# Perceiver block: cross-attention, holographic self-attention and a modulated feed-forward

A Trainium2 kernel in raw Bass, and a series of changes to it. Each change is traced through the code, then its result is given.

The kernel runs as a sequence of blocks in which SP, Pool, DVE, ACT and PE each execute their own instruction stream, ordered by counting semaphores. In `cross_attention` a turn is one tile of four batches and sixteen steps: PE scores two steps ahead, DVE finds peaks and normalises, ACT takes exponentials and copies transposed weights out of PSUM. Once per batch `mix` writes one half of `mix_ps`, `round_mixed` on ACT makes its high part and `store_mixed` on DVE the low part. During the next turn `project` multiplies the finished tile by the output weights into `out_ps`, spread over several steps by `shares`. DVE then adds the result to `x1`, and ACT and DVE keep the row moments for the following blocks.

## The inputs

The reference program's inputs, by name, type and shape:

~~~text
x: float32 [64, 32, 512]
ctx_512: float32 [64, 257, 128]
L0_xattn_Wq: float32 [2048, 512]
L0_xattn_w_kc_q: float32 [16, 128, 384]
L0_xattn_w_kc_kv: float32 [16, 128, 128]
L0_xattn_W_qr: float32 [16, 384, 64]
L0_xattn_W_kr: float32 [16, 128, 64]
L0_xattn_Wo: float32 [512, 2048]
L0_attn_basis_q: float32 [64, 512]
L0_attn_phase_q: float32 [512, 64]
L0_attn_amp_q: float32 [512, 64]
L0_attn_basis_k: float32 [64, 512]
L0_attn_phase_k: float32 [512, 64]
L0_attn_amp_k: float32 [512, 64]
L0_attn_basis_v: float32 [64, 512]
L0_attn_phase_v: float32 [512, 64]
L0_attn_amp_v: float32 [512, 64]
L0_attn_basis_o: float32 [64, 512]
L0_attn_phase_o: float32 [512, 64]
L0_attn_amp_o: float32 [512, 64]
L0_ffn_amp_w: float32 [512, 512]
L0_ffn_amp_b: float32 [512]
L0_ffn_ph_w: float32 [512, 512]
L0_ffn_ph_b: float32 [512]
L0_ffn_ent_w: float32 [2, 512, 2048]
L0_ffn_ent_b: float32 [2, 2048]
L0_ffn_ent_pw: float32 [2, 2048, 512]
L0_ffn_ent_pb: float32 [2, 512]
L0_ffn_path_w: float32 [2, 2, 512, 512]
L0_ffn_path_b: float32 [2, 2, 512]
L0_ffn_phase: float32 [2, 2, 512]
L0_ffn_ln3_g: float32 [2, 512]
L0_ffn_ln3_b: float32 [2, 512]
L0_ffn_ln4_g: float32 [2, 512]
L0_ffn_ln4_b: float32 [2, 512]
~~~

## The kernel

This version passes the check below. Parts that the changes do not touch are left out, as marked.

~~~python
from contextlib import ExitStack
import numpy as np
import concourse.bass as bass
from concourse import mybir
ALU = mybir.AluOpType
ACT = mybir.ActivationFunctionType
F32 = mybir.dt.float32
F32R = mybir.dt.float32r
AX_X = mybir.AxisListType.X
P = 128
B, S, D = 64, 32, 512
L, DC = 257, 128
H, K = 16, 128
DQ, R = 384, 64
HARM, HD = 64, 32
FE = 2048
TILES = B * S // P
BT = P // S
CD, CQ, CF = D // P, DQ // P, FE // P
SG = 8
NSG = S // SG
HG = 4
EPS = 1e-5
PI = float(np.pi)
W_Q, W_KCQ, W_QR, W_QR2, W_KR, W_KV, W_O, W_ALL = np.cumsum([0, D, DQ, CQ * R, CQ * R, P, P, D]).tolist()
def wait(engine, sem, value):
    if isinstance(value, int) and value <= 0:
        return
    engine.wait_ge(sem, value)
def repeat(engine, count, body):
    body(0)
    with engine.Fori(1, count) as i:
        body(i)
# ... lines 34 to 37 left out
def low_part(nc, low, value, high):
    return nc.vector.tensor_tensor(low, value, high.bitcast(F32), ALU.subtract)
class Chain:
    def __init__(self, engine, sem, per_turn=0):
        self.engine, self.sem, self.per_turn, self.base, self.n = engine, sem, per_turn, 0, 0
# ... lines 43 to 50 left out
def normalise_input(nc, x, x_t, ident, eps):
    with ExitStack() as ctx:
        sb = lambda n, s: ctx.enter_context(nc.sbuf_tensor(n, s, F32))
        sem = lambda n: ctx.enter_context(nc.semaphore(n))
# ... lines 55 to 59 left out
        flipped = ctx.enter_context(nc.psum_tensor("a_flipped", [P, 2, D], F32))
# ... lines 61 to 66 left out
        def _(sp):
            def body(i):
                for u in range(4):
                    wait(sp, normed, 4 * i + u - 3)
                    sp.dma_start(xin[:, u], x_tiles[bass.ds(4 * i + u, 1)].rearrange("t p d -> p (t d)")).then_inc(x_loaded[u], 16)
            repeat(sp, TILES // 4, body)
        @block.vector
        def _(dve):
            chain = Chain(dve, chained, 5)
            def body(i):
                chain.turn(i)
                for u in range(4):
                    dve.wait_ge(x_loaded[u], 16 * (i + 1))
                    chain(nc.vector.tensor_reduce(total[:, u:u + 1], xin[:, u], AX_X, ALU.add))
                nc.vector.tensor_scalar(neg_mean[:], total[:], -1.0 / D, None, ALU.mult).then_inc(centred, 1)
                dve.wait_ge(rooted, i + 1)
                chain(nc.vector.reciprocal(rstd[:], deviation[:]))
                for u in range(4):
                    wait(dve, turned, 4 * i + u - 3)
                    nc.vector.tensor_scalar(xn[:, u], xin[:, u], neg_mean[:, u:u + 1], rstd[:, u:u + 1], ALU.add,
                                            ALU.mult).then_inc(normed, 1)
                dve.wait_ge(normed, 4 * i + 4)
            repeat(dve, TILES // 4, body)
        @block.tensor
        def _(pe):
            def body(i):
                for u in range(4):
                    pe.wait_ge(normed, 4 * i + u + 1)
                    wait(pe, stored, 4 * i + u - 1)
                    for c in range(CD):
                        last = nc.tensor.transpose(flipped[:, u % 2, c * P:(c + 1) * P], xn[:, u, c * P:(c + 1) * P], ident[:])
                    last.then_inc(turned, 1)
            repeat(pe, TILES // 4, body)
        @block.scalar
        def _(act):
            def body(i):
                act.wait_ge(centred, i + 1)
                for u in range(4):
                    wait(act, squared, 4 * i + u)
                    nc.scalar.activation(scratch[:], xin[:, u], ACT.Square, bias=neg_mean[:, u:u + 1],
                                         accum_out=squares[:, u:u + 1]).then_inc(squared, 1)
                act.wait_ge(squared, 4 * i + 4)
                nc.scalar.activation(deviation[:], squares[:], ACT.Sqrt, bias=eps[:], scale=1.0 / D).then_inc(rooted, 1)
                for u in range(4):
                    act.wait_ge(turned, 4 * i + u + 1)
                    nc.scalar.activation(
                        x_t[:, :, :, bass.ds((4 * i + u) * BT, BT)].rearrange("p c s b -> p c b s"),
                        flipped[:, u % 2].rearrange("p (c b s) -> p c b s", c=CD, b=BT), ACT.Copy).then_inc(stored, 1)
            repeat(act, TILES // 4, body)
def query_path(nc, packed, rope_q, x_t, w_vo_dram, q_dram):
    with ExitStack() as ctx:
        sb = lambda n, s: ctx.enter_context(nc.sbuf_tensor(n, s, F32))
        sem = lambda n: ctx.enter_context(nc.semaphore(n))
# ... lines 120 to 128 left out
        ps = ctx.enter_context(nc.psum_tensor("b_ps", [P, 8, D], F32))
# ... lines 130 to 138 left out
        STEPS = HG * NSG
        TURNS = H // HG
        LAST = TURNS * STEPS
# ... lines 142 to 144 left out
        def a_count(i, hh, g):
            return (NSG + 1) * (HG * i + hh) + g + 1
        @block.sync
        def _(sp):
            def load(i, hh):
                wait(sp, qc_done, NSG * (HG * (i - 1) + hh + 1))
                sp.dma_start(w[:, hh], packed[bass.ds(HG * i + hh, 1)].rearrange("h p n -> p (h n)")).then_inc(w_loaded[hh], 16)
# ... lines 152 to 155 left out
            def store_weights(i, hh):
                sp.wait_ge(a_stored, a_count(i, hh, NSG))
                sp.dma_start(w_vo_dram[:, bass.ds(HG * i + hh, 1)].rearrange("p h n -> p (h n)"), w_vo[:, hh % 2]).then_inc(w_vo_out[hh % 2], 16)
# ... lines 159 to 182 left out
            def body(i):
                for hh, g, m in turn_steps:
                    n = STEPS * i + m
                    if g == 0:
                        pool.wait_ge(w_loaded[hh], 16 * (i + 1))
                    wait(pool, rot_ready, n - 1)
                    rotated(nc.gpsimd, sin_part[:, m % 2], hh, g, W_QR2, 1).then_inc(sin_ready, 1)
# ... lines 190 to 202 left out
            def body(i):
                first = isinstance(i, int)
                for hh, g, m in turn_steps:
                    n = STEPS * i + m
                    if g == 0:
                        dve.wait_ge(w_loaded[hh], 16 * (i + 1))
                    wait(dve, m_done, n - 1)
                    rotated(nc.vector, rot[:, m % 2], hh, g, W_QR, 0).then_inc(cos_ready, 1)
                    if m or not first:
                        store_m(n - 1, (m - 1) % 2)
                    dve.wait_ge(sin_ready, n + 1)
                    dve.wait_ge(cos_ready, n + 1)
                    nc.vector.tensor_tensor(rot[:, m % 2], rot[:, m % 2], sin_part[:, m % 2], ALU.add).then_inc(rot_ready, 1)
                    if m >= 3 or not first:
                        if (m - 3) % (STEPS // 2) == 0 and not (first and m == 3):
                            wait(dve, staged_out[(m - 3) // (STEPS // 2)], 16 * i)
                        store_qc(n - 3, m - 3)
# ... lines 220 to 260 left out
            def body(i):
                first = isinstance(i, int)
                for hh, g, m in turn_steps:
                    n = STEPS * i + m
                    project_query(i, hh, g)
                    product_m(n, m, hh)
                    if g == NSG - 1:
                        output_weight(i, hh)
                    if m >= 2 or not first:
                        carry_query(n - 2, m - 2)
                    if m >= 1 or not first:
                        reduce_query(n - 1, m - 1, i)
# ... lines 273 to 277 left out
        def _(act):
            def store_qr(n, m):
                act.wait_ge(qr_done, n + 1)
                wait(act, qc_done, n - 1)
                nc.scalar.activation(qr_sb[:, m % 2], ps[0:R, 4 + m % 2], ACT.Copy).then_inc(qr_stored, 1)
            def body(i):
                first = isinstance(i, int)
                for hh, g, m in turn_steps:
                    n = STEPS * i + m
                    act.wait_ge(a_done, a_count(i, hh, g))
                    wait(act, qr_done, n - 1)
                    nc.scalar.activation(q_sb[:, m % 2], ps[:, (hh + g) % 2], ACT.Copy).then_inc(a_stored, 1)
                    if g == NSG - 1:
                        act.wait_ge(a_done, a_count(i, hh, NSG))
                        if hh >= 2 or not first:
                            act.wait_ge(w_vo_out[hh % 2], 16 * (2 * i + hh // 2))
                        nc.scalar.activation(w_vo[:, hh % 2], ps[:, (hh + NSG) % 2], ACT.Copy).then_inc(a_stored, 1)
                    if m >= 1 or not first:
                        store_qr(n - 1, m - 1)
            repeat(act, TURNS, body)
            store_qr(LAST - 1, STEPS - 1)
def cross_attention(nc, cache_t, rope_kv, x, q_dram, w_vo_dram, x1, stat, ident):
    with ExitStack() as ctx:
        sb = lambda n, s, dtype=F32: ctx.enter_context(nc.sbuf_tensor(n, s, dtype))
        pair = lambda n, s: [sb(f"{n}_{part}", s, F32R) for part in ("high", "low")]
        sem = lambda n: ctx.enter_context(nc.semaphore(n))
        CH = H // HG
        STEPS = BT * CH
        table = sb("c_table", [P, 2, L])
        raw = sb("c_raw", [P, BT, L])
        swapped = sb("c_swapped", [P, BT, L])
        part = sb("c_part", [P, 2, L])
        kv_t = sb("c_kv_t", [P, BT, L])
        kv = sb("c_kv", [P, BT, 2, P])
        kv_end = sb("c_kv_end", [1, BT, P])
        q = sb("c_q", [P, BT, H * S])
        peak = sb("c_peak", [P, 4])
        total = sb("c_total", [P, 4])
        inverse = sb("c_inverse", [P, 4])
        e = sb("c_e", [P, 4, L])
        e_t = sb("c_e_t", [P, 2, 2, H * S])
        e_t_end = sb("c_e_t_end", [1, 2, H * S])
        mixed = pair("c_mixed", [P, H, BT, S])
        w_vo = pair("c_w_vo", [P, H, D])
        w_vo_raw = sb("c_w_vo_raw", [P, 4, D])
        scratch = sb("c_scratch", [P, D])
        row_sum, neg_mean, squares = (sb(f"c_{n}", [P, 1]) for n in ("row_sum", "neg_mean", "squares"))
        sc_ps = ctx.enter_context(nc.psum_tensor("c_sc_ps", [P, 2, D], F32))
        et_ps = ctx.enter_context(nc.psum_tensor("c_et_ps", [P, 2, D], F32))
        mix_ps = ctx.enter_context(nc.psum_tensor("c_mix_ps", [P, 2, D], F32))
        out_ps = ctx.enter_context(nc.psum_tensor("c_out_ps", [P, D], F32))
        kv_ps = ctx.enter_context(nc.psum_tensor("c_kv_ps", [P, D], F32))
        table_loaded, x_loaded = sem("c_table_loaded"), sem("c_x_loaded")
        q_loaded = [sem(f"c_q_loaded{u}") for u in range(BT)]
        raw_loaded = [sem(f"c_raw_loaded{u}") for u in range(BT)]
        rotated_, kv_turned, kv_stored, pool_chained = sem("c_rotated"), sem("c_kv_turned"), sem("c_kv_stored"), sem("c_pool_chained")
        scored, peaked, exped, normed = sem("c_scored"), sem("c_peaked"), sem("c_exped"), sem("c_normed")
        turned, et_stored, mix_done, mix_stored = sem("c_turned"), sem("c_et_stored"), sem("c_mix_done"), sem("c_mix_stored")
        out_done, out_free, dve_chained = sem("c_out_done"), sem("c_out_free"), sem("c_dve_chained")
        w_vo_loaded, w_vo_rounded, w_vo_split, mix_rounded = (
            sem(f"c_{n}") for n in ("w_vo_loaded", "w_vo_rounded", "w_vo_split", "mix_rounded"))
        centred, squared, kept = sem("c_centred"), sem("c_squared"), sem("c_kept")
        CHUNKS = B * CH
        block = ctx.enter_context(nc.Block())
        q_in = q_dram.rearrange("b d h s -> b d (h s)")
        @block.sync
        def _(sp):
            sp.dma_start(table[:], rope_kv).then_inc(table_loaded, 16)
            def body(i):
                for u in range(BT):
                    b = BT * i + u
                    if isinstance(i, int):
                        wait(sp, w_vo_split, u)
                        sp.dma_start(w_vo_raw[:], w_vo_dram[:, 4 * u:4 * u + 4]).then_inc(w_vo_loaded, 16)
                    wait(sp, rotated_, b - BT + 1)
                    at = bass.ds(b, 1)
                    sp.dma_start(raw[:, u], cache_t[at].rearrange("b d l -> d (b l)")).then_inc(raw_loaded[u], 16)
                    half = DC // 2
                    for lo, hi in ((0, half), (half, 0)):
                        sp.dma_start(swapped[lo:lo + half, u], cache_t[at, hi:hi + half].rearrange("b d l -> d (b l)")).then_inc(raw_loaded[u], 16)
                    wait(sp, scored, CH * (b - BT + 1))
                    sp.dma_start(q[:, u], q_in[at].rearrange("b d x -> d (b x)")).then_inc(q_loaded[u], 16)
                    if isinstance(i, int) and u == 0:
                        sp.dma_start(x1[:], x.rearrange("(t p) d -> p t d", p=P)).then_inc(x_loaded, 16)
            repeat(sp, TILES, body)
        @block.gpsimd
        def _(pool):
            pool.wait_ge(table_loaded, 16)
            def body(i):
                for u in range(BT):
                    b = BT * i + u
                    pool.wait_ge(raw_loaded[u], 48 * (i + 1))
                    nc.gpsimd.tensor_tensor(part[:, 0], raw[:, u], table[:, 0], ALU.mult).then_inc(pool_chained, 1)
                    nc.gpsimd.tensor_tensor(part[:, 1], swapped[:, u], table[:, 1], ALU.mult).then_inc(pool_chained, 1)
                    pool.wait_ge(pool_chained, 2 * b + 2)
                    wait(pool, scored, CH * (b - BT + 1))
                    wait(pool, kv_turned, b - BT + 1)
                    nc.gpsimd.tensor_tensor(kv_t[:, u], part[:, 0], part[:, 1], ALU.add).then_inc(rotated_, 1)
                    pool.wait_ge(rotated_, b + 1)
            repeat(pool, TILES, body)
        @block.vector
        def _(dve):
            def find_peak(n, j):
                dve.wait_ge(scored, n + 1)
                wait(dve, exped, n - 3)
                nc.vector.tensor_reduce(peak[:, j % 4:j % 4 + 1], sc_ps[:, j % 2, 0:L], AX_X, ALU.max,
                                        negate=True).then_inc(peaked, 1)
            def normalise(n, j):
                k = j % 4
                dve.wait_ge(exped, n + 1)
                nc.vector.reciprocal(inverse[:, k:k + 1], total[:, k:k + 1]).then_inc(dve_chained, 1)
                dve.wait_ge(dve_chained, n + 1)
                nc.vector.tensor_scalar(e[:, k], e[:, k], inverse[:, k:k + 1], None, ALU.mult).then_inc(normed, 1)
            def store_mixed(t, u):
                dve.wait_ge(mix_rounded, BT * t + u + 1)
                low_part(nc, mixed[1][:, :, u], mix_ps[:, u % 2].rearrange("p (h s) -> p h s", h=H), mixed[0][:, :, u]).then_inc(mix_stored, 1)
            def add_out(t):
                dve.wait_ge(out_done, t + 1)
                row = x1[:, bass.ds(t, 1)].rearrange("p t d -> p (t d)")
                nc.vector.scalar_tensor_tensor(row, out_ps[:], 1.0, row, ALU.mult, ALU.add, accum_out=row_sum[:]).then_inc(out_free, 1)
                dve.wait_ge(out_free, t + 2)
                nc.vector.tensor_scalar(neg_mean[:], row_sum[:], -1.0 / D, None, ALU.mult).then_inc(centred, 1)
            def keep_moments(t):
                dve.wait_ge(squared, t + 1)
                nc.vector.tensor_copy(stat[:, 0, bass.ds(t, 1)], neg_mean[:])
                nc.vector.tensor_copy(stat[:, 1, bass.ds(t, 1)], squares[:]).then_inc(kept, 1)
            def body(i):
                first = isinstance(i, int)
                for j in range(STEPS):
                    n = STEPS * i + j
                    find_peak(n, j)
                    if j or not first:
                        normalise(n - 1, j - 1)
                    if j in stores:
                        back, u = stores[j]
                        if not (first and back):
                            store_mixed(i - back, u)
                    if j == 13 and not first:
                        add_out(i - 1)
                    if j == 15 and not first:
                        keep_moments(i - 1)
            stores = {13: (0, 0), 14: (0, 1), 1: (1, 2), 5: (1, 3)}
            dve.wait_ge(x_loaded, 16)
            dve.sem_inc(out_free, 1)
            dve.sem_inc(kept, 1)
            for k in range(H // 4):
                dve.wait_ge(w_vo_rounded, k + 1)
                low_part(nc, w_vo[1][:, 4 * k:4 * k + 4], w_vo_raw[:], w_vo[0][:, 4 * k:4 * k + 4]).then_inc(w_vo_split, 1)
            repeat(dve, TILES, body)
            normalise(CHUNKS - 1, STEPS - 1)
            store_mixed(TILES - 1, BT - 2)
            store_mixed(TILES - 1, BT - 1)
            add_out(TILES - 1)
            keep_moments(TILES - 1)
        @block.scalar
        def _(act):
            def exponential(n, j):
                k = j % 4
                act.wait_ge(peaked, n + 1)
                wait(act, turned, n - 3)
                nc.scalar.activation(e[:, k], sc_ps[:, j % 2, 0:L], ACT.Exp, bias=peak[:, k:k + 1],
                                     accum_out=total[:, k:k + 1]).then_inc(exped, 1)
            def store_turned(n, b, j):
                u, c = (j // CH) % 2, j % CH
                act.wait_ge(turned, n + 1)
                if c == 0:
                    wait(act, mix_done, b - 1)
                nc.scalar.activation(e_t[:, u, :, c * P:(c + 1) * P], et_ps[:, j % 2, 0:2 * P].rearrange("p (k x) -> p k x", k=2), ACT.Copy)
                nc.scalar.activation(e_t_end[:, u, c * P:(c + 1) * P], et_ps[0:1, j % 2, 2 * P:3 * P], ACT.Copy).then_inc(et_stored, 1)
            def square_row(t):
                act.wait_ge(centred, t + 1)
                act.wait_ge(kept, t + 1)
                row = x1[:, bass.ds(t, 1)].rearrange("p t d -> p (t d)")
                nc.scalar.activation(scratch[:], row, ACT.Square, bias=neg_mean[:], accum_out=squares[:]).then_inc(squared, 1)
            def store_kv(b, u):
                act.wait_ge(kv_turned, b + 1)
                wait(act, mix_done, b - BT + 1)
                nc.scalar.activation(kv[:, u], kv_ps[:, 0:2 * P].rearrange("p (k x) -> p k x", k=2), ACT.Copy)
                nc.scalar.activation(kv_end[:, u], kv_ps[0:1, 2 * P:3 * P], ACT.Copy).then_inc(kv_stored, 1)
            def round_mixed(t, u):
                act.wait_ge(mix_done, BT * t + u + 1)
                if u == 0:
                    wait(act, out_done, t)
                nc.scalar.activation(mixed[0][:, :, u], mix_ps[:, u % 2].rearrange("p (h s) -> p h s", h=H), ACT.Copy).then_inc(mix_rounded, 1)
            for k in range(H // 4):
                act.wait_ge(w_vo_loaded, 16 * (k + 1))
                nc.scalar.activation(w_vo[0][:, 4 * k:4 * k + 4], w_vo_raw[:], ACT.Copy).then_inc(w_vo_rounded, 1)
            def body(i):
                first = isinstance(i, int)
                for j in range(STEPS):
                    n, u = STEPS * i + j, j // CH
                    exponential(n, j)
                    if j >= 2 or not first:
                        store_turned(n - 2, BT * i + (j - 2) // CH, (j - 2) % STEPS)
                    if j % CH == 1:
                        store_kv(BT * i + u, u)
                    if j in rounds:
                        back, u = rounds[j]
                        if not (first and back):
                            round_mixed(i - back, u)
                    if j == 14 and not first:
                        square_row(i - 1)
            rounds = {12: (0, 0), 13: (0, 1), 15: (0, 2), 3: (1, 3)}
            repeat(act, TILES, body)
            store_turned(CHUNKS - 2, B - 1, STEPS - 2)
            store_turned(CHUNKS - 1, B - 1, STEPS - 1)
            round_mixed(TILES - 1, BT - 1)
            square_row(TILES - 1)
        @block.tensor
        def _(pe):
            def score(n, b, t, j):
                u, c = j // CH, j % CH
                if c == 0:
                    pe.wait_ge(q_loaded[u], 16 * (t + 1))
                    pe.wait_ge(rotated_, b + 1)
                wait(pe, exped, n - 1)
                nc.tensor.matmul(sc_ps[:, j % 2, 0:L], q[:, u, c * P:(c + 1) * P], kv_t[:, u],
                                 start=True, stop=True).then_inc(scored, 1)
            def turn_kv(b, u):
                pe.wait_ge(rotated_, b + 1)
                wait(pe, kv_stored, b)
                for k in range(2):
                    nc.tensor.transpose(kv_ps[:, k * P:(k + 1) * P], kv_t[:, u, k * P:(k + 1) * P], ident[:])
                nc.tensor.transpose(kv_ps[0:1, 2 * P:3 * P], kv_t[:, u, 2 * P:L], ident[:]).then_inc(kv_turned, 1)
            def turn_weights(n, j):
                pe.wait_ge(normed, n + 1)
                wait(pe, et_stored, n - 1)
                for k in range(2):
                    nc.tensor.transpose(et_ps[:, j % 2, k * P:(k + 1) * P], e[:, j % 4, k * P:(k + 1) * P], ident[:])
                nc.tensor.transpose(et_ps[0:1, j % 2, 2 * P:3 * P], e[:, j % 4, 2 * P:L], ident[:]).then_inc(turned, 1)
            def mix(b, u):
                pe.wait_ge(et_stored, CH * (b + 1))
                pe.wait_ge(kv_stored, b + 1)
                wait(pe, mix_stored, b - 1)
                out = mix_ps[:, u % 2]
                for k in range(2):
                    nc.tensor.matmul(out, kv[:, u, k], e_t[:, u % 2, k], start=k == 0, stop=False)
                nc.tensor.matmul(out, kv_end[:, u], e_t_end[:, u % 2], start=False, stop=True).then_inc(mix_done, 1)
            def project(t, heads):
                if heads[0] == 0:
                    pe.wait_ge(w_vo_split, H // 4)
                    pe.wait_ge(mix_stored, BT * (t + 1))
                    pe.wait_ge(out_free, t + 1)
                for h in heads:
                    last = multiply_parts(nc, out_ps[:], [a[:, h].rearrange("p b s -> p (b s)") for a in mixed],
                                          [w[:, h] for w in w_vo], h == 0, h == H - 1)
                if heads[-1] == H - 1:
                    last.then_inc(out_done, 1)
            shares = {5: range(0, 3), 7: range(3, 6), 8: range(6, 9), 9: range(9, 12), 11: range(12, H)}
            def body(i, first=False, final=False):
                for j in range(STEPS):
                    n, u = STEPS * i + j, j // CH
                    if not (final and j >= STEPS - 2):
                        ahead = (j + 2) % STEPS
                        t = i + (j + 2) // STEPS
                        score(n + 2, BT * t + ahead // CH, t, ahead)
                    if j % CH == 0:
                        turn_kv(BT * i + u, u)
                    if j in shares and not first:
                        project(i - 1, shares[j])
                    if j % CH == 2 and (j > CH or not first):
                        mix(BT * i + u - 1, (u - 1) % BT)
                    if j or not first:
                        turn_weights(n - 1, (j - 1) % STEPS)
            score(0, 0, 0, 0)
            score(1, 0, 0, 1)
            body(0, first=True)
            with pe.Fori(1, TILES - 1) as i:
                body(i)
            body(TILES - 1, final=True)
            turn_weights(CHUNKS - 1, STEPS - 1)
            mix(B - 1, BT - 1)
            project(TILES - 1, range(H))
def root_deviations(nc, stat, eps, name):
    with nc.semaphore(f"{name}_rooted") as rooted, nc.semaphore(f"{name}_inverted") as inverted, nc.Block() as block:
        @block.scalar
        def _(act):
            nc.scalar.activation(stat[:, 1], stat[:, 1], ACT.Sqrt, bias=eps[:], scale=1.0 / D).then_inc(rooted, 1)
        @block.vector
        def _(dve):
            dve.wait_ge(rooted, 1)
            nc.vector.reciprocal(stat[:, 1], stat[:, 1]).then_inc(inverted, 1)
            dve.wait_ge(inverted, 1)
MAGIC = 1.5 * 2.0 ** 23
TURN_HI = 6.28125
TURN_LO = 2 * PI - TURN_HI
def head_of(hh):
    chunk, k = divmod(hh, HG)
    return 8 * (chunk // 2) + 2 * k + chunk % 2
def holo_weights(nc, amp_nat, phase_nat, basis_t, basis_o, amp_o, phase_o, half_pi, basis, score_w, value_w, out_w):
    with ExitStack() as ctx:
        sb = lambda n, s: ctx.enter_context(nc.sbuf_tensor(n, s, F32))
        sem = lambda n: ctx.enter_context(nc.semaphore(n))
        NAT, OUT = CD * 3 * HARM, D
        amp = sb("h_amp", [P, NAT + OUT])
        phase = sb("h_phase", [P, NAT + OUT])
        turns = sb("h_turns", [P, NAT + OUT])
        bo = sb("h_bo", [P, CD, HARM])
        ps = ctx.enter_context(nc.psum_tensor("h_ps", [P, 8, 512], F32))
        loaded, cleared, stepped, cosined, weighed, multiplied, kept = (
            sem(f"h_{n}") for n in ("loaded", "cleared", "stepped", "cosined", "weighed", "multiplied", "kept"))
        block = ctx.enter_context(nc.Block())
        @block.sync
        def _(sp):
            sp.dma_start(phase[:, 0:NAT], phase_nat.rearrange("p t i -> p (t i)")).then_inc(loaded, 16)
            sp.wait_ge(cleared, 1)
            sp.dma_start(phase[0:HARM, NAT:], phase_o).then_inc(loaded, 16)
            sp.dma_start(amp[:, 0:NAT], amp_nat.rearrange("p t i -> p (t i)")).then_inc(loaded, 16)
            sp.wait_ge(cleared, 2)
            sp.dma_start(amp[0:HARM, NAT:], amp_o).then_inc(loaded, 16)
            sp.dma_start(bo[:], basis_o).then_inc(loaded, 16)
            sp.dma_start(basis[:], basis_t).then_inc(loaded, 16)
            sp.wait_ge(loaded, 96)
        @block.vector
        def _(dve):
            nc.vector.memset(phase[:, NAT:], 0.0).then_inc(cleared, 1)
            nc.vector.memset(amp[:, NAT:], 0.0).then_inc(cleared, 1)
            dve.wait_ge(loaded, 96)
            dve.wait_ge(cleared, 2)
            steps = (
                lambda: nc.vector.tensor_scalar(turns[:], phase[:], 1.0 / (2 * PI), MAGIC, ALU.mult, ALU.add),
                lambda: nc.vector.tensor_scalar(turns[:], turns[:], MAGIC, None, ALU.subtract),
                lambda: nc.vector.scalar_tensor_tensor(phase[:], turns[:], -TURN_HI, phase[:], ALU.mult, ALU.add),
                lambda: nc.vector.scalar_tensor_tensor(phase[:], turns[:], -TURN_LO, phase[:], ALU.mult, ALU.add),
            )
            for n, step in enumerate(steps):
                step().then_inc(stepped, 1)
                dve.wait_ge(stepped, n + 1)
            dve.wait_ge(cosined, 2)
            nc.vector.tensor_tensor(amp[:], amp[:], phase[:], ALU.mult).then_inc(weighed, 1)
            dve.wait_ge(weighed, 1)
            nc.vector.tensor_copy(out_w[:], amp[0:HARM, NAT:])
            dve.wait_ge(multiplied, 1)
            nc.vector.tensor_scalar(score_w[:].rearrange("p (t r) j -> p r t j", r=4),
                                    ps[0:HARM, 0:4, 0:4 * HARM].rearrange("p r (t j) -> p r t j", t=4),
                                    float(np.float32(1.0) / np.sqrt(np.float32(HD))), None, ALU.mult).then_inc(kept, 1)
            dve.wait_ge(kept, 1)
        @block.scalar
        def _(act):
            act.wait_ge(stepped, 4)
            nc.scalar.activation(phase[:], phase[:], ACT.Abs).then_inc(cosined, 1)
            act.wait_ge(cosined, 1)
            nc.scalar.activation(phase[:], phase[:], ACT.Sin, bias=half_pi[:], scale=-1.0).then_inc(cosined, 1)
            act.wait_ge(multiplied, 2)
            places = value_w[HARM:2 * HARM].rearrange("p (c cp k kp) j -> p c cp k kp j", c=2, cp=2, k=2)
            for r in range(4):
                for c in range(2):
                    nc.scalar.activation(places[:, c, r % 2, :, r // 2],
                                         ps[HARM:2 * HARM, 4 + r, c * 2 * HARM:(c + 1) * 2 * HARM].rearrange("p (k j) -> p k j", k=2), ACT.Copy)
        @block.tensor
        def _(pe):
            pe.wait_ge(weighed, 1)
            weights = amp[:, 0:NAT].rearrange("p (t w i) -> p t w i", t=CD, w=3)
            def rows(h):
                return slice(h % 4 * HD, h % 4 * HD + HD), h // 4
            for h in range(16):
                at, t = rows(h)
                last = nc.tensor.matmul(ps[0:HARM, h % 4, t * HARM:(t + 1) * HARM], weights[at, t, 0], weights[at, t, 1],
                                        start=True, stop=True)
            last.then_inc(multiplied, 1)
            for hh in range(16):
                h, c, k = head_of(hh), hh // 8, hh % 4 // 2
                at, t = rows(h)
                last = nc.tensor.matmul(ps[HARM:2 * HARM, 4 + h % 4, (2 * c + k) * HARM:(2 * c + k + 1) * HARM], weights[at, t, 2], bo[at, t],
                                        start=True, stop=True)
            last.then_inc(multiplied, 1)
def self_attention(nc, x1, stat, basis, score_w, value_w, out_w, ident):
    with ExitStack() as ctx:
        sb = lambda n, s: ctx.enter_context(nc.sbuf_tensor(n, s, F32))
        sem = lambda n: ctx.enter_context(nc.semaphore(n))
        HH = 16
        xn = sb("d_xn", [P, 2, D])
        xn_t = sb("d_xn_t", [P, CD, P])
        reduced = sb("d_reduced", [P, 2, 2, P])
        u_sb = sb("d_u", [P, 2, BT, HG, S])
        shifted = sb("d_shifted", [P, 2, HH, S])
        e = sb("d_e", [P, 2, HH, S])
        peak, total, inverse = (sb(f"d_{n}", [P, 2, HH]) for n in ("peak", "total", "inverse"))
        e_t = sb("d_e_t", [P, HH, P])
        z_sb = sb("d_z", [P, HH, HARM])
        ro_sb = sb("d_ro", [HARM, P])
        scratch = sb("d_scratch", [P, D])
        row_sum, neg_mean, squares = (sb(f"d_{n}", [P, 1]) for n in ("row_sum", "neg_mean", "squares"))
        ps = ctx.enter_context(nc.psum_tensor("d_ps", [P, 8, D], F32))
        T_BANK, R_BANK, U_BANK, S_BANK, P_BANK, Z_BANK = 0, 1, 2, 4, 5, 6
        fetched, normed, turned, turned_out = sem("d_fetched"), sem("d_normed"), sem("d_turned"), sem("d_turned_out")
        reduced_done, reduced_out = sem("d_reduced_done"), sem("d_reduced_out")
        u_done, u_out_a, u_out_d = sem("d_u_done"), sem("d_u_out_a"), sem("d_u_out_d")
        scored, peaked, shifted_out, exped, summed, inverted, weighed = (
            sem(f"d_{n}") for n in ("scored", "peaked", "shifted_out", "exped", "summed", "inverted", "weighed"))
# ... lines 668 to 672 left out
        TURNS = TILES // 2
        block = ctx.enter_context(nc.Block())
        def row_of(t):
            return x1[:, bass.ds(t, 1)].rearrange("p t d -> p (t d)")
# ... lines 677 to 685 left out
            def body(i):
                for v in range(2):
                    t = 2 * i + v
                    wait(pool, turned, t - 1)
                    nc.gpsimd.tensor_tensor(xn[:, v], row_of(t), stat[:, 0, bass.ds(t, 1)].to_broadcast([P, D]), ALU.add).then_inc(fetched, 1)
                    pool.wait_ge(fetched, t + 1)
                    nc.gpsimd.tensor_tensor(xn[:, v], xn[:, v], stat[:, 1, bass.ds(t, 1)].to_broadcast([P, D]), ALU.mult).then_inc(normed, 1)
            repeat(pool, TURNS, body)
        @block.tensor
        def _(pe):
# ... lines 696 to 754 left out
            def project(t):
                pe.wait_ge(ro_out, t + 1)
                nc.tensor.matmul(ps[:, P_BANK], ro_sb[:], out_w[:], start=True, stop=True).then_inc(out_done, 1)
# ... lines 758 to 776 left out
            with pe.Fori(1, TURNS) as i:
                step(2 * i, 0)
                step(2 * i + 1, 1)
            step(TILES, 0, last=True)
        @block.vector
        def _(dve):
# ... lines 783 to 821 left out
            with dve.Fori(1, TURNS) as i:
                step(2 * i, 0)
                step(2 * i + 1, 1)
            step(TILES, 0, last=True)
        @block.scalar
        def _(act):
# ... lines 828 to 860 left out
            with act.Fori(1, TURNS) as i:
                step(2 * i, 0)
                step(2 * i + 1, 1)
            step(TILES, 0, last=True)
def fold_weights(nc, ent_in, ent_out, path, columns, rows, half_pi, ident, folded, bias, out_norm):
    LAYERS, PW, QUARTERS = 2, 2, 4
    PB, PH = LAYERS, LAYERS + LAYERS * PW
    with ExitStack() as ctx:
        sb = lambda n, s: ctx.enter_context(nc.sbuf_tensor(n, s, F32))
        sem = lambda n: ctx.enter_context(nc.semaphore(n))
        NR = LAYERS + 2 * LAYERS * PW + 2
# ... lines 872 to 880 left out
        ps = ctx.enter_context(nc.psum_tensor("f_ps", [P, CD, D], F32))
        bias_ps = ctx.enter_context(nc.psum_tensor("f_bias_ps", [P, D], F32))
# ... lines 883 to 888 left out
        KQ = CF // QUARTERS
        GAIN, OFFSET, ENT_B = 0, 4 * CD, 8 * CD
        MODS = slice(PH, PH + LAYERS * PW)
# ... lines 892 to 1013 left out
def feed_forward(nc, x2, stat, gate_w, gate_b, folded, bias, out_norm, eps, half_pi, ident, out):
    with ExitStack() as ctx:
        sb = lambda n, s, dtype=F32: ctx.enter_context(nc.sbuf_tensor(n, s, dtype))
        pair = lambda n, s: [sb(f"{n}_{part}", s, F32R) for part in ("high", "low")]
        sem = lambda n: ctx.enter_context(nc.semaphore(n))
        G, STEPS = 4, 4
        UNITS, TURNS = G * STEPS, TILES // G
        T = G * P
# ... lines 1022 to 1032 left out
        turn_ps = ctx.enter_context(nc.psum_tensor("e_turn_ps", [P, 2, D], F32))
        mm_ps = ctx.enter_context(nc.psum_tensor("e_mm_ps", [P, 4, D], F32))
# ... lines 1035 to 1045 left out
        MM = UNITS - G
        def row_of(t):
            return x2[:, bass.ds(t, 1)].rearrange("p t d -> p (t d)")
# ... lines 1049 to 1053 left out
            def body(i):
                sp.wait_ge(summed, G * (i + 1))
                sp.dma_start(out_tiles[bass.ds(i, 1)].rearrange("i p u d -> p (i u) d"), y[:]).then_inc(stored, 16)
# ... lines 1057 to 1061 left out
            def body(i):
                for u in range(G):
                    t = G * i + u
                    wait(pool, x_turned, t - G + 1)
                    nc.gpsimd.tensor_tensor(xn[:, u], row_of(t), stat[:, 0, bass.ds(t, 1)].to_broadcast([P, D]), ALU.add).then_inc(fetched, 1)
                    pool.wait_ge(fetched, t + 1)
                    nc.gpsimd.tensor_tensor(xn[:, u], xn[:, u], stat[:, 1, bass.ds(t, 1)].to_broadcast([P, D]), ALU.mult).then_inc(normed, 1)
                for u in range(G):
                    t = G * i + u
                    done = 2 * t
                    pool.wait_ge(y_normed, UNITS * i + MM + u + 1)
                    nc.gpsimd.tensor_tensor(y[:, u], y[:, u], out_norm[:, 0], ALU.mult).then_inc(gained, 1)
                    pool.wait_ge(gained, done + 1)
                    nc.gpsimd.tensor_tensor(y[:, u], y[:, u], out_norm[:, 1], ALU.add).then_inc(gained, 1)
            repeat(pool, TURNS, body)
        RING = 2 * CD + UNITS
# ... lines 1078 to 1124 left out
            def body(i):
                for u in range(G):
                    turn_input(G * i + u, u)
                pe.wait_ge(x_split, G * (i + 1))
                for r in range(2 * CD):
                    gate(i, r)
                for q in range(UNITS):
                    multiply(i, q)
                    if 2 <= q < MM + 2:
                        turn_y(i, q - 2)
# ... lines 1135 to 1176 left out
            def store_turned(i, q):
                j, u = divmod(q, G)
                act.wait_ge(y_turned, MM * i + q + 1)
                act.wait_ge(multiplied, UNITS * i + q + 1)
                nc.scalar.activation(h_t[0][:, :, u * P:(u + 1) * P], turn_ps[:, q % 2].rearrange("p (c x) -> p c x", c=CD), ACT.Copy).then_inc(y_out, 1)
# ... lines 1182 to 1210 left out
            def body(i):
                for u in range(G):
                    at = slice(u * P, (u + 1) * P)
                    dve.wait_ge(x_turned_out, G * i + u + 1)
                    low_part(nc, xn_t[1][:, :, at], turn_ps[:, u % 2].rearrange("p (c x) -> p c x", c=CD), xn_t[0][:, :, at]).then_inc(x_split, 1)
                dve.wait_ge(sined, i + 1)
                for f in range(CD):
                    dve.wait_ge(sigmad, CD * i + f + 1)
                    nc.vector.scalar_tensor_tensor(angle[:, f], angle[:, f], float(np.sqrt(2.0)), sigma[:, f], ALU.mult, ALU.mult).then_inc(h_ready, 1)
                for f in range(CD):
                    dve.wait_ge(h_rounded, CD * i + f + 1)
                    low_part(nc, h_t[1][:, f], angle[:, f], h_t[0][:, f]).then_inc(h_split, 1)
                for q in range(UNITS):
                    if 3 <= q < MM + 3:
                        split_turned(i, q - 3)
                    take(i, q)
                    if q:
                        normalise(i, q - 1)
                normalise(i, UNITS - 1)
                for u in range(G):
                    dve.wait_ge(gained, 2 * (G * i + u + 1))
                    nc.vector.scalar_tensor_tensor(y[:, u], y[:, u], 1.0, row_of(G * i + u), ALU.mult, ALU.add).then_inc(summed, 1)
            repeat(dve, TURNS, body)
def perceiver_block(nc, x, cache_t, packed, rope_q, rope_kv, amp_nat, phase_nat, basis_t, basis_o, amp_o, phase_o,
                    ent_in, ent_out, path, columns, rows, gate_w, gate_b, out):
    q_dram = nc.dram_tensor("carried_queries", (B, DC, H, S), F32, kind="Internal").ap()
    w_vo_dram = nc.dram_tensor("output_weights", (P, H, D), F32, kind="Internal").ap()
    with ExitStack() as ctx:
        sb = lambda n, s: ctx.enter_context(nc.sbuf_tensor(n, s, F32))
        ident = sb("ident", [P, P])
        stat = sb("stat", [P, 2, TILES])
        eps = sb("eps", [P, 1])
        half_pi = sb("half_pi", [P, 1])
        ready = ctx.enter_context(nc.semaphore("ident_ready"))
# ... lines 1245 to 1254 left out
        with nc.sbuf_tensor("x_t", [P, CD, S, B], F32) as x_t:
            normalise_input(nc, x, x_t, ident, eps)
            query_path(nc, packed, rope_q, x_t, w_vo_dram, q_dram)
        x1 = sb("x1", [P, TILES, D])
        cross_attention(nc, cache_t, rope_kv, x, q_dram, w_vo_dram, x1, stat, ident)
        root_deviations(nc, stat, eps, "x1")
        with ExitStack() as scope:
            basis, score_w, value_w, out_w = (scope.enter_context(nc.sbuf_tensor(n, shape, F32)) for n, shape in (
# ... lines 1263 to 1266 left out
        folded = [ctx.enter_context(nc.sbuf_tensor(f"folded_{part}", [P, 4, CD, D], F32R)) for part in ("high", "low")]
# ... lines 1268 to 1276 left out
def kernel(**inputs):
# ... lines 1278 to 1320 left out
    args = [nc.dram_tensor(name, a.shape, mybir.dt.from_np(a.dtype), kind="ExternalInput").ap() for name, a in arrays.items()]
    out = nc.dram_tensor("out", (B * S, D), F32, kind="ExternalOutput").ap()
# ... lines 1323 to 1326 left out
~~~

## The check

Each version is built for the chip and then run in the instruction-level simulator with its race detector on. The run must end, and the outputs must be finite and agree with the reference within bounds. A version can fail by a data race (a PSUM bank conflict among them), a semaphore race, a deadlock, NaN or inf, wrong values, a read of memory that it has not written, or a refusal by the build. The simulator fills memory that was never written with NaN and refuses most reads of bytes that still belong to an earlier tile.

## Change 1, to the kernel above

~~~diff
--- before.py
+++ after.py
@@ -523,7 +523,7 @@
                                           [w[:, h] for w in w_vo], h == 0, h == H - 1)
                 if heads[-1] == H - 1:
                     last.then_inc(out_done, 1)
-            shares = {5: range(0, 3), 7: range(3, 6), 8: range(6, 9), 9: range(9, 12), 11: range(12, H)}
+            shares = {5: range(0, 2), 7: range(2, 5), 8: range(5, 8), 9: range(8, 11), 11: range(11, 14), 12: range(14, H)}
             def body(i, first=False, final=False):
                 for j in range(STEPS):
                     n, u = STEPS * i + j, j // CH
~~~

The change redistributes the sixteen heads of `project` over six steps instead of five, with the final share at step 12 instead of step 11. Two things are to be checked: whether the ranges in `shares` issue each head exactly once and in order from 0 to `H - 1`, and whether PE reaches the `out_done` increment without needing anything ACT issues after `round_mixed` at step 12.

The ranges hold heads 0–1, 2–4, 5–7, 8–10, 11–13 and 14–15: sixteen heads, each once, in rising step order. Only step 5 has `heads[0] == 0` and takes the three waits; only step 12 has `heads[-1] == H - 1` and increments `out_done`. The Trainium skill's page "TensorE: Matmul & The Clock Gate" says matmuls complete in program order, so that increment covers every earlier share.

At ACT step 12 `round_mixed(i, 0)` waits for `out_done` at i. At PE step 12 `score` for 16i + 14 needs `exped` at 16i + 13, from `exponential` of the same ACT step, issued before the rounding. `turn_kv` needs `kv_stored` at 4i + 3, from ACT step 9, and `rotated_` at 4i + 4, already passed by `score` at step 10. The share itself has no wait. ACT's preceding `store_turned` for 16i + 10 needs `turned` at 16i + 11, from PE step 11.

So PE increments `out_done` while ACT waits, and `add_out` at DVE step 13 follows.

Verdict: it passes the check.

Result: the version passed the check.

## Change 2, to the kernel above

~~~diff
--- before.py
+++ after.py
@@ -416,7 +416,7 @@
                         add_out(i - 1)
                     if j == 15 and not first:
                         keep_moments(i - 1)
-            stores = {13: (0, 0), 14: (0, 1), 1: (1, 2), 5: (1, 3)}
+            stores = {13: (0, 0), 15: (0, 1), 1: (1, 2), 5: (1, 3)}
             dve.wait_ge(x_loaded, 16)
             dve.sem_inc(out_free, 1)
             dve.sem_inc(kept, 1)
@@ -477,7 +477,7 @@
                             round_mixed(i - back, u)
                     if j == 14 and not first:
                         square_row(i - 1)
-            rounds = {12: (0, 0), 13: (0, 1), 15: (0, 2), 3: (1, 3)}
+            rounds = {12: (0, 0), 14: (0, 1), 0: (1, 2), 4: (1, 3)}
             repeat(act, TILES, body)
             store_turned(CHUNKS - 2, B - 1, STEPS - 2)
             store_turned(CHUNKS - 1, B - 1, STEPS - 1)
~~~

The change moves `store_mixed` for a tile's second batch to step 15, and `round_mixed` for its second, third and fourth batches to step 14 and the next tile's steps 0 and 4. Two things are to be checked: whether `mix_rounded` reaches every count that `store_mixed` awaits for the last tile, and whether `mix_stored` reaches the count `project` awaits at step 5 without later PE work.

Each `round_mixed` adds one to `mix_rounded`. In turn 0 keys 0 and 4 are skipped because `first and back` holds, leaving two increments. Turns 1 to 15 add four each, so the loop ends at 62, and `round_mixed(TILES - 1, BT - 1)` after it makes 63. `store_mixed(TILES - 1, BT - 2)` needs 60 + 2 + 1 = 63 and passes on the fourth batch's increment, although `mixed[0][:, :, 2]` still holds the previous tile. `store_mixed(TILES - 1, BT - 1)` needs 64, which nothing adds.

At step 5 `project(i - 1, shares[j])` needs `mix_stored` at 4i, fed by ACT step 4. ACT there needs `turned` at 16i + 3 from PE step 3 and `mix_done` at 4i from PE step 2, so this place holds inside the loop.

After the loop DVE stays blocked. PE's `project(TILES - 1, range(H))` needs `mix_stored` at 64 and has 63; ACT's `square_row` needs `centred` from the `add_out` behind DVE's wait. The stale operand would show only in compared outputs, which a hung run never reaches.

Verdict: it deadlocks.

Result: the version deadlocked.

~~~text
DeadlockException: Deadlock detected!
simulate(): machine quiescent with 10 timeline(s) still parked — deadlock:
  The program has branches, so an instruction said to be still to come may never run.
  Core 0: DVE is stuck at I-2823 (TensorTensor, kernel.py:39): c_mix_rounded (Sem160) is 63 and must be >= 64. Everything found on this core that adds to it has run; ACT I-3157 (Activation, kernel.py:461) is the last in program order.
  Core 0: PE is stuck at I-3831 (EventSemaphore, just before kernel.py:35): c_mix_stored (Sem153) is 63 and must be >= 64. DVE I-2823 (TensorTensor, kernel.py:39) would add 1, but DVE is stuck at it.
[cut]
~~~

## Change 3, to the kernel above

~~~diff
--- before.py
+++ after.py
@@ -416,7 +416,7 @@
                         add_out(i - 1)
                     if j == 15 and not first:
                         keep_moments(i - 1)
-            stores = {13: (0, 0), 14: (0, 1), 1: (1, 2), 5: (1, 3)}
+            stores = {13: (0, 0), 14: (0, 1), 2: (1, 2), 6: (1, 3)}
             dve.wait_ge(x_loaded, 16)
             dve.sem_inc(out_free, 1)
             dve.sem_inc(kept, 1)
~~~

The change moves `store_mixed` for the third and fourth batches of a tile from steps 1 and 5 of the next tile to steps 2 and 6. Two things are to be checked: whether DVE reaches `store_mixed` at step 6 without needing PE work issued after `project` waits on `mix_stored` at step 5, and whether each half of `mix_ps` is stored before `mix` overwrites it.

At step 5 of turn i PE waits in `project(i - 1, shares[j])` for `mix_stored` at 4i, which `store_mixed(i - 1, 3)` adds at DVE step 6. Before it, `find_peak` needs `scored` at 16i + 7, given by the `score` of PE step 4. `normalise` needs `exped` at 16i + 6, from ACT step 5, whose `exponential` needs `turned` at 16i + 2; ACT's step 4 `store_turned` needs 16i + 3, from PE step 3. `mix_rounded` reaches 4i at ACT step 3, after PE step 2's `mix`. All of it precedes PE's wait, so DVE gets there.

`mix(b, u)` writes `mix_ps[:, u % 2]`, one bank, after `wait(pe, mix_stored, b - 1)`. DVE stores in batch order at steps 13, 14, 2 and 6, so that count covers batch b - 2, the half's previous content. Step 6's `mix` needs 4i - 1, added at DVE step 2; step 10's needs 4i, added at DVE step 6. ACT reads a half only after `mix_done`, hence after DVE's read of its earlier content.

Verdict: it passes the check.

Result: the version passed the check.
